# A change to a kernel

A Trainium2 kernel in Tile for eight cores. Each change is traced through the code before it is run; then its result is given, and at the end why.

## The inputs

From the reference program:

~~~python
kernel_name = 'mk_sandwich_d1_jaxref_r4_cc52a4'
_drawn_inputs = setup_float32
def setup_float32(seed: int=0):
    np.random.seed(seed)
    _w = jnp.asarray
    def _L0_attn_setup():
        import jax, jax.numpy as jnp
        import numpy as np
        import math
        D_MODEL = 256
        NUM_HEADS = 16
        key = jax.random.key(0)
        k1, k2, k3 = jax.random.split(key, 3)
        B, S = (2, 512)
        x = jax.random.normal(k1, (B, S, D_MODEL), dtype=jnp.float32)
        W_kqv = jax.random.normal(k2, (D_MODEL, 3 * D_MODEL), dtype=jnp.float32) * (1.0 / math.sqrt(D_MODEL))
        m = jax.random.normal(k3, (NUM_HEADS, 1, 1), dtype=jnp.float32)
        return {'x': x, 'W_kqv': W_kqv, 'm': m}
    _L0_attn_in = _L0_attn_setup()
    def _L0_ffn_setup():
        import jax, jax.numpy as jnp
        import numpy as np
        D_IN, D_HID = (256, 1024)
        def _ternary(key, shape):
            return jax.random.randint(key, shape, -1, 2).astype(jnp.float32)
        def _tlin(x, w, s):
            return jnp.einsum('bsi,oi->bso', x, w) * s
        key = jax.random.key(0)
        ks = jax.random.split(key, 12)
        inv = lambda fan: 1.0 / np.sqrt(fan).astype(np.float32)
        return {'x': jax.random.normal(ks[0], (4, 512, D_IN), dtype=jnp.float32), 'w1_w': _ternary(ks[1], (D_HID, D_IN)), 'w1_s': jax.random.uniform(ks[2], (D_HID,), dtype=jnp.float32) * inv(D_IN), 'w2_w': _ternary(ks[3], (D_HID, D_IN)), 'w2_s': jax.random.uniform(ks[4], (D_HID,), dtype=jnp.float32) * inv(D_IN), 'h1_w': _ternary(ks[5], (D_HID, D_HID)), 'h1_s': jax.random.uniform(ks[6], (D_HID,), dtype=jnp.float32) * inv(D_HID), 'h2_w': _ternary(ks[7], (D_HID, D_HID)), 'h2_s': jax.random.uniform(ks[8], (D_HID,), dtype=jnp.float32) * inv(D_HID), 'w3_w': _ternary(ks[9], (D_IN, D_HID)), 'w3_s': jax.random.uniform(ks[10], (D_IN,), dtype=jnp.float32) * inv(D_HID)}
    _L0_ffn_in = _L0_ffn_setup()
    _d = {'L0_attn_x': _L0_attn_in['x'], 'L0_attn_W_kqv': _L0_attn_in['W_kqv'], 'L0_attn_m': _L0_attn_in['m'], 'L0_ffn_w1_w': _L0_ffn_in['w1_w'], 'L0_ffn_w1_s': _L0_ffn_in['w1_s'], 'L0_ffn_w2_w': _L0_ffn_in['w2_w'], 'L0_ffn_w2_s': _L0_ffn_in['w2_s'], 'L0_ffn_h1_w': _L0_ffn_in['h1_w'], 'L0_ffn_h1_s': _L0_ffn_in['h1_s'], 'L0_ffn_h2_w': _L0_ffn_in['h2_w'], 'L0_ffn_h2_s': _L0_ffn_in['h2_s'], 'L0_ffn_w3_w': _L0_ffn_in['w3_w'], 'L0_ffn_w3_s': _L0_ffn_in['w3_s']}
    _x0 = _d['L0_attn_x']
    _d['L0_attn_x'] = jax.random.normal(jax.random.fold_in(jax.random.key(0), 1), (2, 2048, 256), dtype=_x0.dtype)
    del _x0
    return _d
def setup_float32(seed=0):
    import zlib
    import numpy as np
    out = dict(_drawn_inputs(seed))
    spreads = {}
    factors = {}
    for name, (base, spread) in spreads.items():
        noise = np.random.default_rng([zlib.crc32(name.encode()), seed]).standard_normal(out[name].shape)
        drawn = base * np.exp(spread * noise) if base else spread * noise
        out[name] = jnp.asarray(drawn.astype(out[name].dtype))
    for name, factor in factors.items():
        out[name] = (out[name] * factor).astype(out[name].dtype)
    return out
def setup_inputs():
    return {k: jnp.asarray(v).astype(jnp.bfloat16) for k, v in setup_float32(0).items()}
~~~

## The kernel

This version passes the check below. Parts that the changes do not touch are left out, as marked.

~~~python
import contextlib
import numpy as np
import ml_dtypes
import concourse.bass as bass
from concourse import mybir
BF = mybir.dt.bfloat16
F32 = mybir.dt.float32
I32 = mybir.dt.int32
ALU = mybir.AluOpType
ACT = mybir.ActivationFunctionType
EPS = 1e-5
S = 2048
D = 256
H = 16
HID = 1024
KVW = 784
GRAM_MAX = 3.74
NT = 4
def input_shard_spec():
    return {"L0_attn_x": ("core_a", None, None)}
def _tables():
    bf = ml_dtypes.bfloat16
# ... lines 23 to 30 left out
    for i in range(4):
        q = 4 * n + i
        for a in range(4):
            aug_q[i, 32 * a + 18] = q % 128
            aug_q[i, 32 * a + 19] = q - q % 128
        k_l = np.arange(128)[:, None]
        r = np.arange(32)[None, :]
        strip[i] = np.where(k_l <= 4 * r + i, 0.0, -1.0e30)
    sel = np.zeros((128, 3), np.float32)
# ... lines 40 to 45 left out
    heads = np.kron(np.eye(8), np.ones((16, 16))).astype(np.float32)
    k_c = np.arange(512)[None, :]
    causal = np.stack([np.where(k_c <= 4 * np.arange(128)[:, None] + i, 0.0, -1.0e30) for i in range(4)])
    return own_k.astype(bf), aug_k.astype(bf), aug_q.astype(bf), strip.astype(bf), sel, ident.astype(bf), heads, causal.astype(bf)
class Piece:
    def __init__(self, cost, fn, banks=0, gate=None):
        self.cost, self.fn, self.banks, self.gate = cost, fn, banks, gate
class Stream:
    def __init__(self, pieces):
        self.pieces = pieces
        self.ready = 0.0
def kernel(tc, ins, outs):
# ... lines 58 to 72 left out
    PE = mybir.EngineType.PE
    AC = mybir.EngineType.Activation
    DV = mybir.EngineType.DVE
    PL = mybir.EngineType.Pool
    with contextlib.ExitStack() as st:
        const = st.enter_context(tc.sbuf_pool(name="const", bufs=1))
        stat = st.enter_context(tc.sbuf_pool(name="stat", bufs=6))
        work = st.enter_context(tc.sbuf_pool(name="work", bufs=2))
        zpool = st.enter_context(tc.sbuf_pool(name="zpool", bufs=1))
        ppool = st.enter_context(tc.sbuf_pool(name="ppool", bufs=2))
# ... lines 83 to 86 left out
        def shared(name, mid):
            return const.tile([128, 1024], BF, name=name)[:].rearrange("p (m w) -> p m w", m=mid)
        xk0 = shared("r0", 4)
        xk1 = const.tile([128, 4, D], BF, name="xk1")[:]
        xo = shared("r1", 4)
        own_k = const.tile([128, 128], BF, name="own_k")
        xq = const.tile([128, NT, D], BF, name="xq")
        wsb = const.tile([128, 2, 3 * D], BF, name="wsb")
        ident = const.tile([128, 128], BF, name="ident")
        aug_k = const.tile([128, 512], BF, name="aug_k")
        aug_q = const.tile([128, 512], BF, name="aug_q")
        strip = const.tile([128, 32], BF, name="strip")
        sel = const.tile([128, 3], F32, name="sel")
        mt = const.tile([128, 4], BF, name="mt")
        neg_half = const.tile([128, 4], F32, name="neg_half")
        warm = const.tile([128, 512], BF, name="warm")
        heads = const.tile([128, 128], F32, name="heads")
        ones = const.tile([128, 128], BF, name="ones")
        flag = const.tile([1, 1], I32, name="flag")
        safe = const.tile([128, 1], F32, name="safe")
# ... lines 107 to 109 left out
        nc.scalar.dma_start(out=wsb[:], in_=w_kqv[:, :].rearrange("(c p) n -> p c n", p=128))
        nc.gpsimd.memset(neg_half[:], -0.5)
        nc.vector.memset(mt[:], 0.0)
        nc.vector.memset(warm[:], 0.0)
# ... lines 114 to 116 left out
        pid_s = nc.sync.partition_id()
        pid_p = nc.gpsimd.partition_id() % 4
        pid_t = nc.tensor.partition_id() % 4
        m_v = m_in[:, :, :].rearrange("(g a) b c -> a (b c) g", a=4)
        for a in range(4):
            nc.sync.dma_start(out=mt[32 * a + 16 : 32 * a + 20, :], in_=m_v[a].broadcast_to([4, 4]))
        nc.gpsimd.dma_start(out=heads[:], in_=heads_d[:, :])
        nc.gpsimd.dma_start(out=aug_q[:], in_=aug_q_d[bass.ds(pid_p, 1)].rearrange("o p n -> (o p) n"))
        nc.sync.dma_start(out=aug_k[:], in_=aug_k_d[:, :])
        nc.sync.dma_start(out=xk1, in_=x_n[1])
        xq_src = x[0].rearrange("(t r i) d -> i r t d", t=NT, r=128, i=4)
        nc.gpsimd.dma_start(out=xq[:], in_=xq_src[bass.ds(pid_p, 1)].rearrange("o r t d -> (o r) t d"))
        nc.gpsimd.dma_start(out=strip[:], in_=strip_d[bass.ds(pid_p, 1)].rearrange("o p n -> (o p) n"))
        xo_src = x[0].rearrange("(n i p) d -> i p n d", n=4, i=4)
        nc.gpsimd.dma_start(out=xo[:], in_=xo_src[bass.ds(pid_p, 1)].rearrange("o p n d -> (o p) n d"))
        nc.gpsimd.dma_start(out=own_k[:], in_=own_k_d[bass.ds(pid_p, 1)].rearrange("o p n -> (o p) n"))
        def load_t(name, rows, cols):
            w = ins[name]
            t_ = const.tile([128, cols // 128, rows], BF, name=name + "_T")
            nc.sync.dma_start_transpose(out=t_[:], in_=w[:, :])
            return t_
        def load_s(name, rows):
            sb = const.tile([128, rows], BF, name=name + "_b")[:]
            nc.sync.dma_start(out=sb, in_=ins[name][:].unsqueeze(0).broadcast_to([128, rows]))
            return sb
        sc = {k: load_s(f"L0_ffn_{k}_s", HID) for k in ("w1", "w2", "h1", "h2")}
        sc["w3"] = load_s("L0_ffn_w3_s", D)
# ... lines 144 to 148 left out
        k512 = const.tile([128, 4], F32, name="k512")
        kcol = const.tile([128, 2, 4], F32, name="kcol")
        kaug = const.tile([128, 4, 128], BF, name="kaug")
        qcol = const.tile([128, 4], F32, name="qcol")
        cneg = const.tile([128, 4], F32, name="cneg")
        qaug = const.tile([128, 4, 512], BF, name="qaug")
        wkp = shared("r2", 2).rearrange("p c (h e) -> p c h e", e=32)
        wqp = const.tile([128, 2, H, 32], BF, name="wqp")
        kv = const.tile([128, 16, KVW], BF, name="kv")
        kvs = const.tile([128, 2, KVW], BF, name="kvs")
        kvr = [const.tile([128, 2, 4, KVW], BF, name=f"kvr{n}") for n in range(2)]
# ... lines 160 to 167 left out
        z01 = const.tile([128, 2048], F32, name="z01")
        qz = [const.tile([128, 4, 4, 128], BF, name=f"qz{t}") for t in range(2)]
        h01 = [const.tile([128, 2048], BF, name=f"h{li}_0") for li in range(2)]
        pdall = const.tile([128, 10, 4, 128], BF, name="pdall")
# ... lines 172 to 174 left out
        for c in range(2):
            nc.scalar.activation(
                out=wqp[:, c, :, 0:16], in_=wsb[:, c, 256:512].rearrange("p (h e) -> p h e", e=16),
                func=ACT.Copy, scale=1.0 / 16.0,
            )
            nc.scalar.copy(out=wkp[:, c, :, 0:16], in_=wsb[:, c, 0:256].rearrange("p (h e) -> p h e", e=16))
        clk = {"pe": 0.0, "act": 0.0, "dve": 0.0, "pool": 0.0}
        INF = 1e9
        HOP = 0.15
# ... lines 184 to 186 left out
        streams = []
        when = {}
        def on(eng, after, cost):
            clk[eng] = max(clk[eng], after + HOP) + cost
            return clk[eng]
        def at(t, fn):
            events.append((t, len(events), fn))
        def rstd_of(mv, n):
            r = stat.tile([128, 4], F32, name="rstd")
            nc.vector.tensor_scalar(out=r[:, 0:n], in0=mv, scalar1=EPS, scalar2=None, op0=ALU.add)
            nc.gpsimd.tensor_tensor(out=r[:, 0:n], in0=r[:, 0:n], in1=neg_half[:, 0:n], op=ALU.pow)
            return r
        srcs = {0: (xk0, (0, 1, 2, 3)), 1: (xk1, (0, 1, 2, 3)), "o": (xo, (2, 3)), "q": (xq, (1, 2, 3))}
        xh, mvs, rs = {}, {}, {}
        def ln_stats(n, j):
            src, js = srcs[n]
            if j == js[0]:
                mvs[n] = stat.tile([128, 4, 2], F32, name="mv")
            bs = stat.tile([128, 6], F32, name="bs")
            nc.vector.bn_stats(out=bs[:], in_=src[:, j, :])
            nc.vector.bn_aggr(out=mvs[n][:, j - js[0], :], in_=bs[:])
            return 0.42
        def ln_rstd(n):
            js = srcs[n][1]
            rs[n] = rstd_of(mvs[n][:, 0 : len(js), 1], len(js))
            t = on("pool", clk["dve"] + 0.07, 0.98)
            if n != 0:
                at(t, lambda: ln_norm(n))
            return 0.07
        def ln_norm(n):
            src, js = srcs[n]
            xh[n] = work.tile([128, 4, D], BF, name="xh")
            for k, j in enumerate(js):
                nc.vector.tensor_scalar(
                    out=xh[n][:, k, :], in0=src[:, j, :], scalar1=mvs[n][:, k, 0:1], scalar2=rs[n][:, k : k + 1],
                    op0=ALU.subtract, op1=ALU.mult,
                )
            when["xh", n] = on("dve", 0.0, 0.257 * len(js))
        qa, xt = {}, {}
        def evac(eng, done, cost):
            t = on(eng, done, cost)
            bank_free.append(t + HOP)
            return t
        def tr_piece(n, done):
            m = len(srcs[n][1])
            pst = ps_m.tile([128, 2, 512], BF, name="ps")
            xt[n] = shared("r3", 2) if n == 0 else const.tile([128, 2, 128 * m], BF, name=f"xt_{n}")[:]
            for lo in range(0, m, 2):
                hi = min(lo + 2, m)
                for j in range(lo, hi):
                    for c in range(2):
                        nc.tensor.transpose(
                            pst[:, c, 128 * j : 128 * (j + 1)], xh[n][:, j, 128 * c : 128 * (c + 1)], ident[:]
                        )
                part = slice(128 * lo, 128 * hi)
                nc.vector.tensor_copy(out=xt[n][:, :, part], in_=pst[:, :, part])
            proj.ready = evac("dve", done, 0.5)
            if n == 0:
                gram_small()
                for g in range(4):
                    nc.vector.tensor_scalar(
                        out=qaug[:, g, :], in0=aug_q[:], scalar1=qcol[:, g : g + 1], scalar2=None, op0=ALU.add
                    )
                clk["dve"] += 1.05
        spread_at = {}
        def spread(t):
            for a in range(4):
                rows = slice(32 * a, 32 * a + 32)
                nc.gpsimd.tensor_copy(out=qz[t % 2][rows, a], in_=qa[t][rows])
            spread_at[t] = max(clk["pool"], max(clk["pe"], clk["dve"])) + 2.5
            clk["pool"] = spread_at[t]
        def q_piece(t, done):
            ps = ps_m.tile([128, 4, 128], F32, name="ps")
            qa[t] = const.tile([128, 4, 128], BF, name=f"qa{t}")
# ... lines 261 to 270 left out
            nc.vector.scalar_tensor_tensor(
                out=qa[t][:], in0=ps[:], scalar=safe[:, 0:1], in1=qaug[:, :, 128 * t : 128 * (t + 1)],
                op0=ALU.mult, op1=ALU.add,
            )
            t_ = evac("dve", done, 0.66)
            when["q", t] = t_
            if t < 2 or t - 2 in ends:
                spread(t)
        def k_piece(n, g, done):
            ps = ps_m.tile([128, 4, 128], F32, name="ps")
            for c in range(2):
                nc.tensor.matmul(
                    ps[:], lhsT=wkp[:, c, 4 * g : 4 * g + 4, :], rhs=xt[n][:, c, :], start=(c == 0), stop=(c == 1)
                )
            nc.vector.scalar_tensor_tensor(
                out=ka[:, 4 * n : 4 * n + 4, g, :], in0=ps[:], scalar=kcol[:, n, g : g + 1],
                in1=aug_k[:].rearrange("p (k c) -> p k c", k=4), op0=ALU.add, op1=ALU.add,
            )
            when["k", n, g] = evac("dve", done, 0.66)
        def v_piece(n, jj, done):
            ps = ps_m.tile([128, 2, D], F32, name="ps")
            for u in range(2):
                j = 2 * jj + u
                for c in range(2):
                    nc.tensor.matmul(
                        ps[:, u, :], lhsT=xt[n][:, c, 128 * j : 128 * (j + 1)], rhs=wsb[:, c, 512:768],
                        start=(c == 0), stop=(c == 1),
                    )
            j0 = 4 * n + 2 * jj
            nc.scalar.copy(out=va[:, j0 : j0 + 2, :, 0:16], in_=ps[:].rearrange("p u (h e) -> p u h e", e=16))
            when["v", n, jj] = evac("act", done, 0.48)
        def own_k_piece(n, done):
            ps = ps_m.tile([128, 4, 128], F32, name="ps")
            for g in range(4):
                for c in range(2):
                    nc.tensor.matmul(
                        ps[:, g, :], lhsT=wkp[:, c, 4 * g : 4 * g + 4, :], rhs=xt["o"][:, c, 128 * (n - 2) : 128 * (n - 1)],
                        start=(c == 0), stop=(c == 1),
                    )
            nc.vector.scalar_tensor_tensor(
                out=kas[:, n - 2], in0=ps[:], scalar=k512[:, n : n + 1], in1=kaug[:], op0=ALU.add, op1=ALU.add
            )
            evac("dve", done, 0.66)
        def own_v_piece(n, done):
            ps = ps_m.tile([128, D], F32, name="ps")
# ... lines 316 to 320 left out
            nc.scalar.copy(out=vas[:, n - 2, :, 0:16], in_=ps[:].rearrange("p (h e) -> p h e", e=16))
            t = evac("act", done, 0.27)
            share(n)
            t = max(t, 33.0) + 5.0 * n
            when.update({("k", n, g): t for g in range(4)})
            when.update({("v", n, jj): t for jj in range(2)})
        def share(n):
            if n == 2:
# ... lines 329 to 333 left out
                slots, kvs[:, n - 2], remote_sem=cx.sems[n - 2], repeat="R p f -> S p R f"
            )
            cx.wait_inc(cx.sems[n - 2], inc, acquire=[slots])
            nc.sync.dma_start(
                out=kv[:, 4 * n : 4 * n + 4, :],
                in_=kvr[n - 2][:, bass.ds(pid_s // 4, 1)].rearrange("p o r f -> p (o r) f"),
            )
            if n == 3:
                share_stack.close()
        share_stack = contextlib.ExitStack()
        cxs = []
        banks = []
        for t in range(NT):
            for s in range(t + 1):
                for h in range(H):
                    banks.append((t, s, h))
        units = []
        p_ = 0
        while p_ < len(banks):
            n = 3 if len(units) % 2 == 0 else 2
            unit = [b for b in banks[p_ : p_ + n] if b[0] == banks[p_][0]]
            units.append(unit)
            p_ += len(unit)
        NU = len(units)
        sps, pts, otile, attn = {}, {}, {}, {}
        WIN, ENOUGH, SLOW = 3.413, 3060, 1.625
        cols = {-1: ENOUGH}
        dense = [0]
        QUOTA = 2000
        WHOLE = 1000
        def window():
            return int((clk["pe"] + 8.6) / WIN)
        def fast():
            return cols.get(window() - 1, 0) >= ENOUGH
        def pe_time(start, cost, n):
            clk["pe"] = start
            while cost > 1e-9:
                k = window()
                room = WIN * (k + 1) - 8.6 - clk["pe"] + 1e-6
                slow = 1.0 if fast() else SLOW
                part = min(cost, room / slow)
                cols[k] = cols.get(k, 0) + n * part / cost
                n -= n * part / cost
                cost -= part
                clk["pe"] += part * slow
            cols[window()] = cols.get(window(), 0) + n
        def lagging():
            k = window()
            gone = (clk["pe"] + 8.6 - WIN * k) / WIN
            return cols.get(k, 0) < (ENOUGH + 300) * gone
        def emit_qk(u, whole=False):
            n = 3 if u % 2 == 0 else 2
            ps = ps_s.tile([128, n, 512], F32, name=f"s{n}")
            sps[u] = ps
            for kk in range(4):
                for b, (t, s, h) in enumerate(units[u]):
                    g, a = h // 4, h % 4
                    lo = 32 * kk if s == t else 0
                    if whole:
                        nc.tensor.matmul(
                            ps[:, b, 128 * kk + lo : 128 * kk + 128], lhsT=ka[:, 4 * s + kk, g, :],
# ... lines 395 to 403 left out
        def strided(base, dims):
            return bass.AP(tensor=base.tensor, offset=base.offset, ap=[base.ap[0]] + dims)
        def emit_exp(u):
            n = 3 if u % 2 == 0 else 2
            ps = sps.pop(u)
            diag = [b for b, (t, s, h) in enumerate(units[u]) if s == t]
            full = [b for b, (t, s, h) in enumerate(units[u]) if s != t]
            src = {}
            if diag:
                d0, d1 = diag[0], diag[-1] + 1
# ... lines 414 to 416 left out
                mk = strip[:].unsqueeze(1).unsqueeze(1).broadcast_to([128, nd, 4, 32])
                nc.vector.tensor_tensor(out=strips, in0=strips, in1=mk, op=ALU.add)
                pd = pdiag[n, (u // 2) % 2]
                for b in diag:
                    src[b] = pd
            if full:
                f0, f1 = full[0], full[-1] + 1
                pt = ppool.tile([128, n, 4, 128], BF, name=f"pt{n}")
                for b in full:
                    src[b] = pt
                nc.scalar.activation(
                    out=pt[:, f0:f1].rearrange("p a k q -> p a (k q)"), in_=ps[:, f0:f1, :], func=ACT.Exp
                )
            if diag:
                for kk in range(4):
                    lo = 32 * kk
                    nc.scalar.activation(
                        out=pd[:, d0:d1, kk, lo:128], in_=ps[:, d0:d1, 128 * kk + lo : 128 * kk + 128], func=ACT.Exp
                    )
            pts[u] = src
        def emit_pv(u):
            src = pts.pop(u)
            for b, (t, s, h) in enumerate(units[u]):
                first = s == 0 and h == 0
                if first:
                    otile[t] = ps_o.tile([128, 512], F32, name="o")[:, 0 : H * 17].rearrange("p (h e) -> p h e", e=17)
                for kk in range(4):
                    nc.tensor.matmul(
                        otile[t][:, h, :], lhsT=src[b][:, b, kk, :], rhs=va[:, 4 * s + kk, h, :],
                        start=(first and kk == 0), stop=(s == t and kk == 3), skip_group_check=True,
                    )
                if s == t and h == H - 1:
                    o = otile[t]
                    rec = stat.tile([128, H], F32, name="rec")
                    nc.vector.reciprocal(rec[:], o[:, :, 16])
                    at = work.tile([128, H, 16], F32, name="at")
                    nc.vector.tensor_tensor(
                        out=at[:], in0=o[:, :, 0:16], in1=rec[:].unsqueeze(2).broadcast_to([128, H, 16]), op=ALU.mult
                    )
                    attn[t] = at
        gram = {}
        def gram_rows():
            ps = ps_m.tile([128, 4, 128], F32, name="ps")
            for j in range(4):
                for c in range(2):
                    w = wsb[:, c, 128 * j : 128 * (j + 1)]
                    nc.tensor.matmul(ps[:, j, :], lhsT=w, rhs=w, start=(c == 0), stop=(c == 1))
            ab = work.tile([128, 4, 128], F32, name="th")
            nc.scalar.activation(out=ab[:], in_=ps[:], func=ACT.Abs)
            zeros = warm[:].unsqueeze(1).broadcast_to([128, 4, 512])
            nc.scalar.copy(out=qz[0][:].rearrange("p a g q -> p a (g q)"), in_=zeros)
            gram["abs"] = ab
        def gram_check():
            ab = gram["abs"]
            nc.gpsimd.tensor_tensor(
                out=ab[:], in0=ab[:], in1=heads[:].unsqueeze(1).broadcast_to([128, 4, 128]), op=ALU.mult
            )
            nc.gpsimd.memset(qz[1][:], 0.0)
        def gram_small():
            sums = stat.tile([128, 4], F32, name="sums")
            rows = stat.tile([128, 4], BF, name="rows")
            nc.vector.tensor_reduce(out=sums[:], in_=gram["abs"][:], axis=mybir.AxisListType.X, op=ALU.add)
            nc.vector.tensor_scalar(out=rows[:], in0=sums[:], scalar1=GRAM_MAX, scalar2=None, op0=ALU.is_le)
            gram["rows"] = rows
            clk["dve"] += 0.8
        def gram_safe(done):
            ps = ps_m.tile([128, 512], F32, name="ps")
            for j in range(4):
                nc.tensor.matmul(
                    ps[:, 0:1], lhsT=ones[:], rhs=gram["rows"][:, j : j + 1], start=(j == 0), stop=(j == 3)
                )
            nc.vector.tensor_scalar(out=safe[:], in0=ps[:, 0:1], scalar1=511.5, scalar2=None, op0=ALU.is_ge)
            nc.gpsimd.tensor_scalar(out=flag[:], in0=safe[0:1, :], scalar1=0.5, scalar2=None, op0=ALU.is_lt)
            evac("dve", done, 0.1)
        def true_q():
            hat = z01[:, 0:512].bitcast(BF).rearrange("p (j d) -> p j d", j=4)
            xts = z01[:, 512:1024].bitcast(BF).rearrange("p (c k) -> p c k", c=2)
            mv = work.tile([128, 4, 2], F32, name="mv_again")
            bs = work.tile([128, 4, 6], F32, name="bs_again")
            for j in range(4):
                nc.vector.bn_stats(out=bs[:, j, :], in_=xq[:, j, :])
                nc.vector.bn_aggr(out=mv[:, j, :], in_=bs[:, j, :])
            r = rstd_of(mv[:, :, 1], 4)
            pst = ps_m.tile([128, 2, 512], BF, name="ps")
            for j in range(4):
                nc.vector.tensor_scalar(
                    out=hat[:, j, :], in0=xq[:, j, :], scalar1=mv[:, j, 0:1], scalar2=r[:, j : j + 1],
                    op0=ALU.subtract, op1=ALU.mult,
                )
                for c in range(2):
                    nc.tensor.transpose(
# ... lines 508 to 510 left out
            for t in range(NT):
                ps = ps_m.tile([128, 4, 128], F32, name="ps")
# ... lines 513 to 518 left out
                nc.vector.tensor_tensor(
                    out=qa[t][:], in0=ps[:], in1=qaug[:, :, 128 * t : 128 * (t + 1)], op=ALU.add
                )
        def true_max():
            causal = const.tile([128, 512], BF, name="aug_k")
            nc.gpsimd.dma_start(out=causal[:], in_=causal_d[bass.ds(pid_p, 1)].rearrange("o p n -> (o p) n"))
            m2 = z01[:, 1024:1280].bitcast(BF).rearrange("p (g c) -> p g c", g=4)
            mx = z01[:, 1280:1344].rearrange("p (n h) -> p n h", n=4)
            top = z01[:, 1344:1360]
            nc.vector.memset(m2, 0.0)
            for t in range(NT):
                nc.vector.memset(mx, -3.0e38)
                for n in range(t + 1):
                    for h0, nh in ((0, 3), (3, 2), (5, 3), (8, 2), (10, 3), (13, 2), (15, 1)):
                        w = 2 if nh == 2 else 3
                        ps = ps_s.tile([128, w, 512], F32, name=f"s{w}")
# ... lines 535 to 540 left out
                        if t == n:
                            nc.vector.tensor_tensor(
                                out=ps[:, 0:nh, :], in0=ps[:, 0:nh, :],
                                in1=causal[:].unsqueeze(1).broadcast_to([128, nh, 512]), op=ALU.add,
                            )
                        nc.vector.tensor_reduce(
                            out=mx[:, n, h0 : h0 + nh], in_=ps[:, 0:nh, :], axis=mybir.AxisListType.X, op=ALU.max
                        )
                nc.vector.tensor_reduce(
                    out=top, in_=mx.rearrange("p n h -> p h n"), axis=mybir.AxisListType.X, op=ALU.max
                )
                nc.vector.tensor_scalar(
                    out=m2.rearrange("p g (a e) -> p g a e", e=32)[:, :, :, 20],
                    in0=top.rearrange("p (g a) -> p g a", a=4), scalar1=-1.0, scalar2=None, op0=ALU.mult,
                )
                ps = ps_m.tile([128, 4, 128], F32, name="ps")
                for g in range(4):
                    nc.tensor.matmul(ps[:, g, :], lhsT=m2[:, g, :], rhs=ident[:], start=True, stop=True)
                nc.vector.tensor_tensor(out=qa[t][:], in0=qa[t][:], in1=ps[:], op=ALU.add)
        def redo():
            again.append(1)
# ... lines 562 to 564 left out
            with coll as cc:
                ccs[0] = cc
                for u in range(NU):
# ... lines 568 to 571 left out
                    if u == unit_of(t):
                        ends[t] = max(clk.values())
                        streams[:] = [ffn_stream([t], [None, None])]
                        run(lambda: not events and not any(s.pieces for s in streams))
        def small_ln(src, out_tile, after, cont):
            mv = stat.tile([128, 2], F32, name="mv1")
            bs = stat.tile([128, 6], F32, name="bs1")
            nc.vector.bn_stats(out=bs[:], in_=src)
            nc.vector.bn_aggr(out=mv[:], in_=bs[:])
            r = rstd_of(mv[:, 1:2], 1)
            t = on("pool", on("dve", after, 0.55), 0.54)
            def norm():
                nc.vector.tensor_scalar(
                    out=out_tile, in0=src, scalar1=mv[:, 0:1], scalar2=r[:, 0:1], op0=ALU.subtract, op1=ALU.mult
                )
                cont(on("dve", t, 0.3))
            at(t, norm)
        def ffn_pre(t, hold, after, cont):
            if t < 2:
                x1 = const.tile([128, D], F32, name=f"x1_{t}")[:]
            else:
                x1 = const.tile([128, HID], BF, name=f"L0_ffn_w{t - 1}_s_b")[:].bitcast(F32)[:, 0:D]
            xhat = const.tile([128, D], BF, name=f"xf_{t}")
            hold["x1", t], hold["xh", t] = x1, xhat
            def second(t1):
                nc.vector.tensor_tensor(out=x1, in0=x1, in1=xq[:, t, :], op=ALU.add)
                small_ln(x1, xhat[:], on("dve", t1 - HOP, 0.28), cont)
            small_ln(attn[t][:].rearrange("p h e -> p (h e)"), x1, after, second)
        def finish(t, po, x1, after, cont):
            l2 = work.tile([128, D], F32, name="l2")
            def send(t1):
                mines[t] = const.tile([128, D], BF, name=f"mine{t % 2}")
                nc.vector.tensor_tensor(out=mines[t][:], in0=l2[:], in1=x1, op=ALU.add)
                cont(on("dve", t1 - HOP, 0.28))
                cc, sem = ccs[0], ccs[0].sems[t]
                inc = cc.remote_dma_broadcast_einops(everys[t], mines[t][:], remote_sem=sem, repeat="R p f -> S p R f")
                cc.wait_inc(sem, inc, acquire=[everys[t]])
                dst = out[:, :, :].rearrange("b (t r i) d -> t b r i d", t=NT, r=128, i=4)[t]
                for b in range(2):
                    queue = nc.scalar if b and nxt["qk"] == NU and not any(s_.pieces for s_ in streams) else nc.sync
                    queue.dma_start(out=dst[b], in_=everys[t][:, 4 * b : 4 * b + 4, :])
            small_ln(po, l2[:], after, send)
        def ffn_tr(tiles, hold, pst):
            w = 128 * len(tiles)
            for k, t in enumerate(tiles):
                for c in range(2):
                    nc.tensor.transpose(
                        pst[:, c, 128 * k : 128 * (k + 1)], hold["xh", t][:, 128 * c : 128 * (c + 1)], ident[:]
                    )
            name = "aug_q" if tiles[0] == 0 or again else f"xt1_{tiles[0]}"
            xt1 = const.tile([128, 512 if name == "aug_q" else 256], BF, name=name)[:, 0 : 2 * w]
# ... lines 623 to 631 left out
        def glu(pa, pb, dst, w, done, cont):
            th = work.tile([128, 512], F32, name="th")
            tv = th[:].rearrange("p (u w) -> p u w", w=w)
            nc.scalar.activation(out=tv, in_=pa, func=ACT.Tanh, scale=0.5)
            t = on("act", done, 0.48)
            def mul():
                nc.vector.scalar_tensor_tensor(out=tv, in0=tv, scalar=1.0, in1=pa, op0=ALU.add, op1=ALU.mult)
                nc.vector.scalar_tensor_tensor(out=dst, in0=tv, scalar=0.5, in1=pb, op0=ALU.mult, op1=ALU.mult)
                cont(on("dve", t, 1.35))
            at(t, mul)
        def ffn_stream(tiles, windows):
            hold = {}
# ... lines 644 to 648 left out
            def ready_at(t):
                s.ready = t + HOP
            def tr(done):
                ffn_tr(tiles, hold, ps_m.tile([128, 2, w], BF, name="ps")[:])
                ready_at(evac("dve", done, 0.35))
            def l0(q, which, done):
                wt = (w1t, w2t)[which]
                p = ps_m.tile([128, per, w], F32, name="ps")
# ... lines 657 to 665 left out
                    def after(t):
                        bank_free.extend([t + HOP] * 2)
                        if q == 8 // per - 1:
                            ready_at(t)
# ... lines 670 to 672 left out
            def hidden(li, mm, done):
                if mm % per == 0:
                    hold["pp"] = ps_m.tile([128, per, w], F32, name="ps")
                if mm == 0:
                    if tiles[0] == 0 or again:
                        hold["z", li] = z01[:, 0 : 8 * w].rearrange("p (m w) -> p m w", w=w)
                    else:
                        hold["z", li] = zpool.tile([128, 8, w], F32, name=f"z_{tiles[0]}")[:]
# ... lines 681 to 686 left out
                if mm % per == per - 1 and over and (mm < per or ("done", li) in hold):
                    nc.scalar.activation(
                        out=hold[f"h{li + 1}"][:, mm - per + 1 : mm + 1, :], in_=pp[:], func=ACT.Gelu
                    )
                    hold["done", li] = True
# ... lines 692 to 703 left out
            def gelu(li):
                for hf in range(2):
                    nc.scalar.activation(
                        out=hold[f"h{li + 1}"][:, 4 * hf : 4 * hf + 4, :],
                        in_=hold["z", li][:, 4 * hf : 4 * hf + 4, :], func=ACT.Gelu,
                    )
            def last(k, done):
                po = ps_m.tile([128, D], F32, name="ps")
                for c in range(8):
                    nc.tensor.matmul(
                        po[:], lhsT=hold["h2"][:, c, 128 * k : 128 * (k + 1)], rhs=w3t[:, c, :],
                        start=(c == 0), stop=(c == 7),
                    )
                finish(tiles[k], po[:], hold["x1", tiles[k]], done, lambda t: bank_free.append(t + HOP))
# ... lines 718 to 731 left out
            def pre_done(t):
                left[0] -= 1
                if not left[0]:
                    ready_at(t)
# ... lines 736 to 738 left out
        def flush_window(win):
            t0 = clk["act"] + (0.0 if over else 1.283)
            for fn, cost, s in win["fns"]:
                fn()
                t0 += cost
                s.ready = t0 + HOP
            win["fns"].clear()
            if nxt["qk"] < NU:
                t0 += 1.283
            else:
                over.append(1)
            clk["act"] = t0
# ... lines 751 to 761 left out
        def gate_time(p):
            return 0.0 if p.gate is None else when.get(p.gate, INF)
        def piece_ready(s):
            p = s.pieces[0]
            r = max(s.ready, gate_time(p))
            if p.banks:
                r = max(r, min(bank_free) if bank_free else INF)
            return r
        def take(s):
            p = s.pieces.pop(0)
            start = max(clk["pe"], s.ready) + (0.11 if last_op[0] != "fill" else 0.0)
            last_op[0] = "fill"
            if p.banks:
                bank_free.sort()
                start = max(start, bank_free.pop(0))
            pe_time(start, p.cost, p.cost * 1940)
            dense[0] += p.cost * 1940
            p.fn(clk["pe"])
        def qk_ready():
            u = nxt["qk"]
            if u >= NU or u - nxt["pv"] > 2:
                return INF
            r = exp_done.get(u - 2, 0.0)
            for t, s, h in units[u]:
                r = max(r, when.get(("q", t), INF), when.get(("k", s, h // 4), INF))
            return r
        def pv_ready():
            u = nxt["pv"]
            if u >= nxt["qk"]:
                return INF
            r = exp_done[u]
            for t, s, h in units[u]:
                r = max(r, when.get(("v", s, 0), INF), when.get(("v", s, 1), INF))
                if s == 0 and h == 0 and t > 0:
                    r = max(r, out_free[t - 1] + HOP)
            return r
        def do_qk():
            u = nxt["qk"]
# ... lines 800 to 814 left out
            if diag:
                t = on("dve", t, 0.13 * n + 0.08)
            exp_done[u] = on("act", t, 0.2 + 0.268 * n if diag else 0.05 + 0.427 * n) + HOP
            emit_exp(u)
        def do_pv():
# ... lines 820 to 825 left out
            for t in range(NT):
                if u == unit_of(t):
                    ends[t] = out_free[t] = on("dve", clk["pe"], 0.55)
                    if t + 2 in qa:
                        spread(t + 2)
# ... lines 831 to 833 left out
        def tile_done(t):
# ... lines 835 to 840 left out
            elif t == 3:
                for win in (win_a, win_b, win_c):
                    if win["fns"]:
                        at(0.0, lambda win=win: flush_window(win))
                streams.insert(0, last_stream())
                unsafe.append(nc.values_load(flag[:], min_val=0, max_val=1))
        def unit_of(t):
            idx = max(i for i, b in enumerate(banks) if b[0] == t)
            return next(k for k, un in enumerate(units) if banks[idx] in un)
        def pump(force=False):
            while True:
# ... lines 852 to 857 left out
            for eng in ("dve", "pool"):
                while bg[eng] and (force or max(clk[eng], bg[eng][0][0]) <= clk["pe"] + 0.05):
                    avail, fn, key = bg[eng].pop(0)
                    cost = fn()
                    t = on(eng, avail - HOP, cost)
                    if key is not None:
                        when[key] = t + HOP
                    if force:
                        return
        def keep_warm(k):
            ps = ps_m.tile([128, 512], F32, name="ps")
            pe_time(clk["pe"], 0.264 * k, 512 * k)
            for _ in range(k):
                nc.tensor.matmul(ps[:], lhsT=warm[:, 0:128], rhs=warm[:], start=True, stop=True)
        def run(until):
            while not until():
# ... lines 874 to 884 left out
                times = [c[0] for c in cand if c[0] < INF] + [e[0] for e in events]
                times += [max(clk[e], bg[e][0][0]) for e in bg if bg[e]]
                if not times and until():
                    break
# ... lines 889 to 891 left out
                if gap > 0.2 and bank_free and bank_free[0] <= clk["pe"]:
                    keep_warm(int(gap / (0.27 if fast() else 0.43)) + 1)
                clk["pe"] = max(clk["pe"] + 0.01, min(times))
        win_a = {"n": 1, "fns": []}
        win_b = {"n": 2, "fns": []}
        win_c = {"n": 1, "fns": []}
        def fold(eng, wt, name, lo, hi):
            def fn():
                sb = sc[name]
                eng.tensor_tensor(
                    out=wt[:, lo:hi, :], in0=wt[:, lo:hi, :],
                    in1=sb.unsqueeze(1).broadcast_to([128, hi - lo, sb.shape[1]]), op=ALU.mult,
                )
                return (hi - lo) * sb.shape[1] * (0.00058 if eng is nc.vector else 0.00202)
            return fn
        def last_stream():
            t = NT - 1
# ... lines 909 to 912 left out
            def tr(done):
                ffn_tr([t], hold, ps_o.tile([128, 512], F32, name="o")[:, 0:128].bitcast(BF).rearrange("p (c w) -> p c w", c=2))
                s.ready = on("act", done, 0.3) + HOP
                hold["p"] = [
                    ps_s.tile([128, 2, 4, 128], F32, name="s2"), ps_s.tile([128, 3, 4, 128], F32, name="s3")
                ]
            def l0(hf, which, done):
# ... lines 920 to 927 left out
                if which:
                    glu(
                        hold["p"][hf][:, 0], hold["p"][hf][:, 1], hold["h0"][:, 4 * hf : 4 * hf + 4, :], 128, done,
                        lambda t_: when.update({key(0, hf): t_ + HOP}),
                    )
            def hidden(li, ch, mm, done):
                if ch == 0 and mm % 4 == 0:
                    if li == 0 and mm:
                        pp = ps_o.tile([128, 512], F32, name="o")[:].rearrange("p (m w) -> p m w", w=128)
                    else:
                        n = 3 if li and not mm else 2
                        pp = ps_s.tile([128, n, 4, 128], F32, name=f"s{n}")[:, 0]
# ... lines 940 to 947 left out
                if ch == 1 and mm % 4 == 3:
                    def act():
                        nc.scalar.activation(
                            out=hold[f"h{li + 1}"][:, mm - 3 : mm + 1, :], in_=pp, func=ACT.Gelu
                        )
                        over.append(1)
                        when[key(li + 1, mm // 4)] = on("act", done, 0.45) + HOP
                    if not over:
                        clk["act"] += 1.283
                    act()
            def last(ch, done):
                if ch == 0:
                    hold["po"] = ps_o.tile([128, 512], F32, name="o")
                po = hold["po"][:, 0:D]
                for c in range(4 * ch, 4 * ch + 4):
                    nc.tensor.matmul(po, lhsT=hold["h2"][:, c, :], rhs=w3t[:, c, :], start=(c == 0), stop=(c == 7))
                if ch:
                    finish(t, po, hold["x1", t], done, lambda t_: None)
            ps = s.pieces
            ps.append(Piece(0.14, tr))
# ... lines 968 to 976 left out
            def pre_done(t_):
                s.ready = t_ + HOP
            ffn_pre(t, hold, ends[t], pre_done)
            return s
        wps = ps_s.tile([128, 3, 512], F32, name="s3")
        for k in range(14):
            if k == 7:
                gram_rows()
            nc.tensor.matmul(wps[:, 0, :], lhsT=warm[:, 0:128], rhs=warm[:], start=True, stop=True)
        for j in range(4):
            ln_stats(0, j)
        ln_rstd(0)
        nc.vector.tensor_scalar(out=qcol[:], in0=mt[:], scalar1=sel[:, 0:1], scalar2=None, op0=ALU.mult)
        nc.vector.tensor_scalar(out=cneg[:], in0=mt[:], scalar1=0.0, scalar2=-1.0, op0=ALU.max, op1=ALU.mult)
        nc.vector.tensor_scalar(out=cneg[:], in0=cneg[:], scalar1=sel[:, 1:2], scalar2=None, op0=ALU.mult)
        for n in range(4):
            nc.vector.tensor_scalar(
                out=k512[:, n : n + 1], in0=sel[:, 2:3], scalar1=512.0 * n, scalar2=None, op0=ALU.mult
            )
            if n < 2:
                nc.vector.tensor_scalar(
                    out=kcol[:, n, :], in0=cneg[:], scalar1=k512[:, n : n + 1], scalar2=None, op0=ALU.add
                )
        ln_norm(0)
        gram_check()
        clk.update(pe=7.5, act=5.0, dve=7.5, pool=6.0)
        when["xh", 0] = 7.4
        def make_kaug():
            for g in range(4):
                nc.vector.tensor_scalar(
                    out=kaug[:, g, :], in0=own_k[:], scalar1=cneg[:, g : g + 1], scalar2=None, op0=ALU.add
                )
            return 0.5
        for n in ("q", 1, "o"):
            for j in srcs[n][1]:
                bg["dve"].append((0.0, lambda n=n, j=j: ln_stats(n, j), None))
            bg["dve"].append((0.0, lambda n=n: ln_rstd(n), None))
            if n == "o":
                bg["dve"].append((0.0, make_kaug, None))
        bg["dve"].append((17.0, fold(nc.vector, w1t, "w1", 0, 2), ("f", "w1")))
        bg["dve"].append((19.0, fold(nc.vector, w2t, "w2", 0, 2), ("f", "w2")))
        for c in range(8):
            bg["dve"].append((27.0, fold(nc.vector, h1t, "h1", c, c + 1), ("f", "h1") if c == 7 else None))
        for c in range(8):
            bg["pool"].append((36.0, fold(nc.gpsimd, h2t, "h2", c, c + 1), ("f", "h2") if c == 7 else None))
        for c in range(8):
            bg["pool"].append((36.0, fold(nc.gpsimd, w3t, "w3", c, c + 1), ("f", "w3") if c == 7 else None))
        proj = Stream([])
        def chunk(n):
            kp = [Piece(0.53, lambda d, g=g: k_piece(n, g, d), 1) for g in range(4)]
            vp = [Piece(0.53, lambda d, jj=jj: v_piece(n, jj, d), 1) for jj in range(2)]
            return [kp[0], kp[1], vp[0], vp[1], kp[2], kp[3]]
        qp = [Piece(0.53, lambda d, t=t: q_piece(t, d), 1) for t in range(4)]
        proj.pieces += [Piece(0.55, lambda d: tr_piece(0, d), 1, gate=("xh", 0)), Piece(0.1, gram_safe, 1), qp[0]] + chunk(0)
        proj.pieces += [Piece(0.42, lambda d: tr_piece("q", d), 1, gate=("xh", "q")), qp[1]]
        proj.pieces += [Piece(0.55, lambda d: tr_piece(1, d), 1, gate=("xh", 1))] + chunk(1)
        proj.pieces += [Piece(0.28, lambda d: tr_piece("o", d), 1, gate=("xh", "o"))]
        for n in range(2, 4):
            proj.pieces += [Piece(0.53, lambda d, n=n: own_k_piece(n, d), 1)]
            proj.pieces += [Piece(0.26, lambda d, n=n: own_v_piece(n, d), 1)]
        proj.pieces += qp[2:4]
        streams.append(proj)
        run(lambda: nxt["pv"] == NU)
        print("CLK", clk, [len(s.pieces) for s in streams], ends)
# ... lines 1041 to 1046 left out
~~~

## The check

Each version is built for the chip and then run in the instruction-level simulator with its race detector on. The run must end, and the outputs must be finite and agree with the reference within bounds. A version can fail by a data race, a semaphore race, a deadlock, NaN or inf, wrong values, a read of memory that it has not written, or a refusal by the build. The simulator fills memory that was never written with NaN and refuses most reads of bytes that still belong to an earlier tile. Tile gives a tile its slot at its first write; tiles of one tag take their slots in the order in which the code first writes them, while other ready work may be reordered; a deadlock over slots is found when the kernel is built. The race detector takes semaphore waits and drains, with what follows from them, as order. Queue order serves between TensorE's matmuls and transposes, except in the row-tile case below; on another engine it does not order a compute instruction's write after an earlier compute instruction's read, whatever the distance. It also counts as data races, when nothing orders them, two engines on one PSUM bank and 32-partition quadrant, reads included; two matmuls from different row tiles of one tiling mode into one bank and quadrant; and two Pool instructions in which different Q7 cores both read or both write the same 16 partitions, the cores being counted from each operand's start partition. A wait on an engine's compute instruction covers its earlier compute instructions. Most reads of SBUF or PSUM bytes last written under another tensor's name are refused, padding included.

## Change 1, to the kernel above

~~~diff
--- before.py
+++ after.py
@@ -222,6 +222,33 @@
                     op0=ALU.subtract, op1=ALU.mult,
                 )
             when["xh", n] = on("dve", 0.0, 0.257 * len(js))
+        def act_ln(n):
+            src = srcs[n][0]
+            sums = const.tile([128, 2, 4], F32, name="sums2")
+            xh[n] = work.tile([128, 4, D], BF, name="xh")
+            for j in range(4):
+                nc.scalar.activation(
+                    out=xh[n][:, j, :], in_=src[:, j, :], func=ACT.Copy, scale=1.0 / D, accum_out=sums[:, 0, j : j + 1]
+                )
+                nc.scalar.activation(
+                    out=xh[n][:, j, :], in_=src[:, j, :], func=ACT.Square, scale=D**-0.5, accum_out=sums[:, 1, j : j + 1]
+                )
+            r = const.tile([128, 2, 4], F32, name="rstd2")
+            mean, sq, rs_, nb = sums[:, 0], sums[:, 1], r[:, 0], r[:, 1]
+            nc.gpsimd.tensor_tensor(out=rs_, in0=mean, in1=mean, op=ALU.mult)
+            nc.gpsimd.tensor_tensor(out=sq, in0=sq, in1=rs_, op=ALU.subtract)
+            nc.gpsimd.tensor_scalar(out=sq, in0=sq, scalar1=0.0, scalar2=EPS, op0=ALU.max, op1=ALU.add)
+            nc.gpsimd.tensor_tensor(out=rs_, in0=sq, in1=neg_half[:], op=ALU.pow)
+            nc.gpsimd.tensor_tensor(out=nb, in0=mean, in1=rs_, op=ALU.mult)
+            nc.gpsimd.tensor_scalar(out=nb, in0=nb, scalar1=-1.0, scalar2=None, op0=ALU.mult)
+            def norm():
+                for j in range(4):
+                    nc.scalar.activation(
+                        out=xh[n][:, j, :], in_=src[:, j, :], func=ACT.Identity,
+                        scale=r[:, 0, j : j + 1], bias=r[:, 1, j : j + 1],
+                    )
+                when["xh", n] = on("act", 0.0, 1.35)
+            return norm
         qa, xt = {}, {}
         def evac(eng, done, cost):
             t = on(eng, done, cost)
@@ -361,6 +388,7 @@
         dense = [0]
         QUOTA = 2000
         WHOLE = 1000
+        ACT_NORM = 13.5
         def window():
             return int((clk["pe"] + 8.6) / WIN)
         def fast():
@@ -473,8 +501,8 @@
             )
             nc.gpsimd.memset(qz[1][:], 0.0)
         def gram_small():
-            sums = stat.tile([128, 4], F32, name="sums")
-            rows = stat.tile([128, 4], BF, name="rows")
+            sums = const.tile([128, 4], F32, name="sums")
+            rows = const.tile([128, 4], BF, name="rows")
             nc.vector.tensor_reduce(out=sums[:], in_=gram["abs"][:], axis=mybir.AxisListType.X, op=ALU.add)
             nc.vector.tensor_scalar(out=rows[:], in0=sums[:], scalar1=GRAM_MAX, scalar2=None, op0=ALU.is_le)
             gram["rows"] = rows
@@ -1007,7 +1035,9 @@
                     out=kaug[:, g, :], in0=own_k[:], scalar1=cneg[:, g : g + 1], scalar2=None, op0=ALU.add
                 )
             return 0.5
-        for n in ("q", 1, "o"):
+        norm_1 = act_ln(1)
+        at(ACT_NORM, norm_1)
+        for n in ("q", "o"):
             for j in srcs[n][1]:
                 bg["dve"].append((0.0, lambda n=n, j=j: ln_stats(n, j), None))
             bg["dve"].append((0.0, lambda n=n: ln_rstd(n), None))
~~~

### Trace

**Step 1. The hunks.**
- Hunk 1 adds `act_ln(n)`. It makes const tiles `sums2` and `rstd2` ([128,2,4] F32), takes a tile of work tag `xh` (2 slots), and adds eight ScalarE passes with `accum_out`, six Pool ops, and a closure of four ScalarE passes.
- Hunk 2 adds `ACT_NORM = 13.5`, an event time.
- Hunk 3 moves `sums` and `rows` from `stat` (6 slots) to `const` (1 slot).
- Hunk 4 calls `act_ln(1)` before `run`, registers `norm_1` as an event, and drops chunk 1 from the DVE background list.

**Step 2. Does the new arithmetic give the same normalisation?**
The Copy pass has `scale=1.0 / D`, so the sum over 256 columns of x/256 is the mean. The Square pass has `scale=D**-0.5` = 1/16, so the sum of (x/16)² is the mean square.

Pool then forms `rs_ = mean*mean`, `sq = sq - rs_`, `max(sq, 0) + EPS`, and a power with `neg_half` (-0.5). That is rstd. `nb = mean*rs_`, then times -1. Identity with scale r[:,0,j] and bias r[:,1,j] gives x·rstd − mean·rstd, which equals the old `(x - mean) * rstd`.

The sums are fp32 and the x values are of order one, so cancellation is negligible. The clamp and EPS keep the power's base positive. The values agree.

**Step 3. Are the operands legal?**
`src` is `xk1`, an AP of [128,4,256]; `src[:, j, :]` is [128,256], as is `xh[n][:, j, :]`. `accum_out` is [128,1] fp32. The Trainium skill's ScalarE page gives an ACTIVATE an accumulator output, and a scale and bias that may be immediates or [128,1] per-partition operands.

Copy with a float scale already appears in the `wqp` loop. Pool touches only SBUF; `sums[:, 0]` and `neg_half[:]` are both [128,4] fp32, and `ALU.pow` on Pool is the form `rstd_of` uses. No sum is accumulated in bf16. Whether the builder takes `accum_out` under that name cannot be read here, but nothing speaks against it.

**Step 4. Who writes each byte before its first read?**
`sums2` columns [0,j] and [1,j], j=0..3, are all written by the eight passes before Pool reads `mean` and `sq`. In `rstd2`, `rs_` is written by the first multiply and `nb` by the fifth op; both are complete before `norm` reads them. `neg_half` is filled by a Pool memset near the top, and `xk1` by its sync DMA.

xh[1] holds junk from Copy and Square, then all four j are overwritten by Identity. The reader, `tr_piece(1)`, is gated on `("xh", 1)`, which is set only inside `norm`. Transposes are therefore traced after the final writes and depend on them, not on the junk.

**Step 5. Same-engine hazards among the added instructions.**
On ScalarE, xh[1] block j is written three times with no read between, so no write follows a read there. Accumulator columns are distinct.

On Pool, `rs_` is read by the subtract and rewritten by the pow, a write after a read. The chain is subtract (writes `sq`), tensor_scalar (reads and writes `sq`), pow (reads `sq`). The pow must wait on the tensor_scalar for its data, and a wait on an engine's compute instruction covers its earlier compute instructions, the subtract included. The in-place `nb` scaling waits on the multiply before it.

All Pool operands start at partition 0, so core k meets only its own 16 partitions. ScalarE to Pool and back are tracked tile dependencies. No race appears.

**Step 6. The `xh` rotation with two slots.**
Before, the first-write order was 0, q, 1, o. Now it is 0, 1, q, o, because `act_ln(1)` writes straight after `ln_norm(0)`.
- xh[0] takes slot 0, xh[1] slot 1.
- xh["q"] needs slot 0, released by the transposes of `tr_piece(0)`.
- xh["o"] formerly waited for `tr_piece("q")`; with xh[1] in slot 1 it takes whichever slot `tr_piece("q")` or `tr_piece(1)` frees first.

The piece order is tr 0, gram_safe, q0, chunk 0, tr q, q1, tr 1, chunk 1, tr o. xh["q"] waits on tr 0, before tr q. xh["o"] waits at worst on tr 1, before tr o. The order agrees with the rotation.

**Step 7. Can xh["o"] stall DVE ahead of work that tr 1 needs?**
`ln_norm("o")` may be traced near 13, while tr 1 is traced only after `norm_1` at 13.5 plus 1.35. If DVE sat on that write in trace order, the evacuations of q0, chunk 0 and q1 that free `ps` banks would sit behind it, and PE could not reach tr 1.

A tile without a free slot, however, is not yet ready at its first write, and other ready work may go ahead of it, unless `tc.manual_schedule` fixes the order of its engine. The evacuations use tag `ps` and const tiles, not `xh`. tr 1 needs xh[1] (ScalarE, Pool, DMA), `ident` and a `ps` bank; none depends on xh["o"]. No cycle follows from the printed lines; the remaining risk is how the scheduler ranks this wait, or a fixed order on DVE.

**Step 8. Do other tags get caught by the delay?**
`mv` now has three tenants (0, q, o) instead of four, in six slots. `rstd` loses one likewise. `bs` has ten statistics calls instead of fourteen in this phase. Later `small_ln` uses `mv1` and `bs1`, and shares `rstd` with its six slots.

`xo` lives in `r1`; a later tenant of `r1` is not visible in the printed lines, so nothing is concluded there. `xk1` has its own name and no later tenant is printed.

**Step 9. Moved tiles.**
`gram_small` is called once, from `tr_piece` with n == 0. `sums` is written by the reduce and read by the next op; `rows` is read by `gram_safe`. One slot each suffices. Space shrinks: twelve small stat slots go, four small const tiles come.

**Step 10. Does the event fire, and is anything orphaned?**
`at(ACT_NORM, norm_1)` passes a zero-argument closure, as the other callers do. `mvs[1]` and `rs[1]` were read only by `ln_norm(1)`, which is no longer called. `make_kaug` still follows "o". The firing code in `pump` is left out in part; other events use the same list.

**Step 11. Weighing.**
No printed line leads to a fault. The riskiest new access is the first write of xh["o"], which needs a freed slot of `xh`; the proj order, with `tr_piece("q")` and `tr_piece(1)` before `tr_piece("o")`, likely closes it. Next comes the builder's view of `accum_out`. The forecast is a pass, with a slot deadlock as the main alternative.

Verdict before the run: it passes the check (chance of passing: 71 in 100).

### Result

The version passed the check.

## Why change 1 passed

A near version was refused by the build:

~~~text
ValueError: Not enough space for pool "ppool" with 10 kb per partition, max_allocated=0 in MemoryType.SB. There was 9.875 kb per partition left
Pool allocated at kernel.py:101
~~~

From that version to this one:

~~~diff
--- before.py
+++ after.py
@@ -225,5 +225,5 @@
         def act_ln(n):
             src = srcs[n][0]
-            sums = stat.tile([128, 2, 4], F32, name="sums2")
+            sums = const.tile([128, 2, 4], F32, name="sums2")
             xh[n] = work.tile([128, 4, D], BF, name="xh")
             for j in range(4):
@@ -234,5 +234,5 @@
                     out=xh[n][:, j, :], in_=src[:, j, :], func=ACT.Square, scale=D**-0.5, accum_out=sums[:, 1, j : j + 1]
                 )
-            r = stat.tile([128, 2, 4], F32, name="rstd2")
+            r = const.tile([128, 2, 4], F32, name="rstd2")
             mean, sq, rs_, nb = sums[:, 0], sums[:, 1], r[:, 0], r[:, 1]
             nc.gpsimd.tensor_tensor(out=rs_, in0=mean, in1=mean, op=ALU.mult)
@@ -502,6 +502,6 @@
             nc.gpsimd.memset(qz[1][:], 0.0)
         def gram_small():
-            sums = stat.tile([128, 4], F32, name="sums")
-            rows = stat.tile([128, 4], BF, name="rows")
+            sums = const.tile([128, 4], F32, name="sums")
+            rows = const.tile([128, 4], BF, name="rows")
             nc.vector.tensor_reduce(out=sums[:], in_=gram["abs"][:], axis=mybir.AxisListType.X, op=ALU.add)
             nc.vector.tensor_scalar(out=rows[:], in0=sums[:], scalar1=GRAM_MAX, scalar2=None, op0=ALU.is_le)
~~~

Space is where the near version broke. `stat` is opened with `bufs=6`, `const` with `bufs=1`, so a name costs six slots in one and one in the other.

`ppool` needs its 10 kb exactly: `pt3` is 3 × 4 × 128 × 2 = 3072 bytes, `pt2` is 2048, and two slots of each make 10,240. The near version kept `sums2`, `rstd2`, `sums` and `rows` in `stat`. With slots padded to 32 bytes per partition, that is 4 × 6 × 32 = 768 bytes, and the message reports 9.875 kb left, 128 bytes short. Written as `sums = const.tile([128, 2, 4], F32, name="sums2")` and its three companions, the same tiles take 4 × 32 = 128 bytes. The 640 bytes saved leave about 10.5 kb. The rule, that a pool must fit in the space that is left, comes from the message; the slot counts come from the code.

One slot each is enough: `act_ln(1)` is called once, and `gram_small` runs once, under `if n == 0:`.

The `xh` slots are freed in the piece order: `tr_piece("q")` and `tr_piece(1)` precede `tr_piece("o")` in `proj.pieces`, and the piece of `tr_piece(1)`, which stands before `chunk(1)`, is gated on `("xh", 1)`, set in `norm`.

On a chip. No chip run of this version is shown, and a pass in the simulator leaves that open.

The trace in hindsight. The forecast was right. Steps 6 and 9 decided it: the `xh` slots are freed in the piece order, and one slot suffices for each moved tile. Step 9 saw "Space shrinks" correctly (12 × 32 = 384 bytes go, 4 × 32 = 128 come) but did not count what `sums2` and `rstd2` would cost in `stat`: 2 × 6 × 32 = 384 bytes, where the kernel before the change had 10.25 kb left for 10. By the same count those two in `const` would have fitted without the move of `sums` and `rows`, which adds further room.

Step 8 is false: "ten statistics calls instead of fourteen". `srcs` gives 4 + 4 + 2 + 3 = 13 before and 9 after; the conclusion stands. Step 10 is also wrong that `mvs[1]` was read only by `ln_norm(1)`: `ln_rstd(1)` read it too, but that call is gone as well, so nothing is orphaned.

Step 7 rested on the scheduler letting other work pass a waiting `xh["o"]`; step 10 rested partly on `pump`, left out in part; step 8 left `r1` open. The pass shows that none of these brought a fault in this build and simulation, and it settles step 3's doubt about `accum_out`.

To carry over. When a change adds small tiles to a pool with several buffers in a kernel whose SBUF is nearly full, multiply each new tag's largest padded tile by its `bufs` and compare the sum with the space that is left; for a tile moved to a one-slot pool, check that one slot is enough, as here, where its function is called once.
